# A fused pre-norm graph-attention layer: hand-synchronised five-engine pipeline over 128 column chunks with split-half accumulation

A Trainium2 kernel in raw Bass, reviewed for correctness before it was run.

## The reference

~~~python
import numpy as np
import jax
import jax.numpy as jnp
def _softmax(x, axis=-1):
    return jax.nn.softmax(x, axis=axis)
def _gelu(x):
    return jax.nn.gelu(x, approximate=True)
def _silu(x):
    return jax.nn.silu(x)
def _sigmoid(x):
    return jax.nn.sigmoid(x)
def _layernorm(x, axis=-1, eps=1e-5):
    m = jnp.mean(x, axis=axis, keepdims=True)
    v = jnp.var(x, axis=axis, keepdims=True)
    return (x - m) / jnp.sqrt(v + eps)
def _scatter_add(tgt, idx, src, axis=0):
    return tgt.at[idx].add(src)
def _segment_sum(src, seg, n):
    return jax.ops.segment_sum(src, seg, n)
kernel_name = 'mk_adj_preln_d1_adj_256_011546'
def setup_inputs(seed: int = 0):
    np.random.seed(seed)
    _w = jnp.asarray
    def _rec_inputs():
        import jax
        import jax.numpy as jnp
        _gk = jax.random.key(seed)
        x = -0.0005207 + 1.001 * jax.random.normal(jax.random.fold_in(_gk, 1), (8, 2048, 256), jnp.float32)
        _a = jax.random.bernoulli(jax.random.fold_in(_gk, 2), 0.00195312, (8, 2048, 2048))
        adj = _a.astype(jnp.int32)
        return x, adj
    x, adj = _rec_inputs()
    def _L0_gnn_setup():
        import jax, jax.numpy as jnp
        import numpy as np
        ALPHA = 0.2
        MASK_FILL = -9000000000000000.0
        key = jax.random.key(seed)
        k1, k2, k3, k4 = jax.random.split(key, 4)
        bs, N, fin, fout = (4, 2048, 256, 256)
        h = jax.random.normal(k1, (bs, N, fin), dtype=jnp.float32)
        attn_mask = jax.random.randint(k2, (bs, N, N), 0, 2, dtype=jnp.int32)
        W = jax.random.normal(k3, (fin, fout), dtype=jnp.float32) * 0.0884
        a = jax.random.normal(k4, (2 * fout, 1), dtype=jnp.float32) * 0.105
        return {'h': h, 'attn_mask': attn_mask, 'W': W, 'a': a}
    _L0_gnn_all = _L0_gnn_setup()
    _L0_gnn_in = {k: v for k, v in _L0_gnn_all.items() if k in ('W', 'a', )}
    del _L0_gnn_all
    return {
        "x": x,
        "adj": adj,
        "L0_gnn_W": _L0_gnn_in["W"],
        "L0_gnn_a": _L0_gnn_in["a"],
    }
def reference(x, adj, L0_gnn_W, L0_gnn_a):
    import jax
    import jax.numpy as jnp
    def _L0_gnn_ref(h, attn_mask, W, a):
        import jax, jax.numpy as jnp
        import numpy as np
        ALPHA = 0.2
        MASK_FILL = -9000000000000000.0
        fout = W.shape[1]
        Wh = jnp.einsum('bnf,fo->bno', h, W)
        a1 = a[:fout, 0]
        a2 = a[fout:, 0]
        f1 = Wh @ a1
        f2 = Wh @ a2
        e = f1[:, :, None] + f2[:, None, :]
        e = jnp.where(e >= 0, e, ALPHA * e)
        attention = jnp.where(attn_mask > 0, e, MASK_FILL)
        attention = jax.nn.softmax(attention, axis=1)
        h_prime = jnp.einsum('bij,bjo->bio', attention, Wh)
        return jax.nn.elu(h_prime)
    h = jnp.maximum(_layernorm(x, axis=-1), 0.0)
    x = x + _L0_gnn_ref(h, adj, L0_gnn_W, L0_gnn_a)
    return x
_drawn_inputs = setup_inputs
def setup_inputs(seed=0):
    import zlib
    import numpy as np
    out = dict(_drawn_inputs(seed))
    spreads = {}
    factors = {}
    for name, (base, spread) in spreads.items():
        noise = np.random.default_rng([zlib.crc32(name.encode()), seed]).standard_normal(out[name].shape)
        drawn = base * np.exp(spread * noise) if base else spread * noise
        out[name] = jnp.asarray(drawn.astype(out[name].dtype))
    for name, factor in factors.items():
        out[name] = (out[name] * factor).astype(out[name].dtype)
    return out
~~~

## The kernel

A first version; none has passed the check yet.

The kernel computes layer norm, ReLU, the projection, masked column softmax, aggregation, ELU and the residual add for eight graphs in one software pipeline. Each step handles one 128-column chunk of the adjacency and prepares the projection about sixteen chunks ahead. The lower output rows accumulate directly in four PSUM banks, and the upper rows are kept as fp16 pairs and multiplied later, one row block per step. Values are split into fp16 or bf16 high and low parts so that the matmuls keep near-fp32 accuracy.

~~~python
from contextlib import ExitStack
from math import log
import concourse.bass as bass
from concourse import mybir
ALU = mybir.AluOpType
ACT = mybir.ActivationFunctionType
AX_X = mybir.AxisListType.X
F32 = mybir.dt.float32
F16 = mybir.dt.float16
BF16 = mybir.dt.bfloat16
I32 = mybir.dt.int32
ABSMAX = bass.bass_isa.ReduceOp.absmax
P = 128
ALPHA = 0.2
EPS = 1e-5
NOT_AN_EDGE = 2.0 ** 56
P_BITS = 14
W_TOP = 16.0
def graph_attention(nc, x, adj, W, a, out):
    B, N, F = x.shape
    FO = W.shape[1]
    C = N // P
    HALF = N // 2
    NB = HALF // P
    G = C // 2
    KC = F // P
    FW = FO + 2
    R = 4
    assert F == FO == 256 and C == 16 and NB == 8 and G == 8
    with ExitStack() as ctx:
        def sb(name, shape, dt):
            return ctx.enter_context(nc.sbuf_tensor(name, shape, dt))
        def psum(name, shape, dt):
            return ctx.enter_context(nc.psum_tensor(name, shape, dt))
        def sem(name):
            return ctx.enter_context(nc.semaphore(name))
        raw = sb("raw", [P, 2, C, P], I32)
        neg = sb("neg", [P, 2, C, P], BF16)
        f1_row = sb("f1_row", [P, N], F32)
        f1_row_leaky = sb("f1_row_leaky", [P, N], F32)
        prob = sb("prob", [P, 2, N], F32)
        direct = sb("direct", [P, 2, 2, HALF], F16)
        stored = sb("stored", [P, 2, G, 2, HALF], F16)
        wh = sb("wh", [P, C, FO], F32)
        v = sb("v", [P, C, 2, FO], F16)
        part = sb("part", [P, NB, FO], F32)
        z_direct = sb("z_direct", [P, NB, FO], F32)
        z_st = sb("z_st", [P, R, FO], F32)
        elu = sb("elu", [P, R, FO], F32)
        x_in = sb("x_in", [P, 2, F], F32)
        y = sb("y_st", [P, R, FO], F32)
        xn = sb("xn", [P, 2, F], F32)
        h_t = sb("h_t", [P, 2, 2, KC, P], F16)
        f12 = sb("f12", [P, C, 2], F32)
        f1_rest = sb("f1_rest", [P, 2, C], F32)
        f1_cols = sb("f1_cols", [P, 3, C], BF16)
        f1_parts = sb("f1_parts", [3 * C, P], BF16)
        pick = sb("pick", [3 * C, C, P], BF16)
        ident = sb("ident", [P, P], F32)
        ident_b = sb("ident_b", [P, P], BF16)
        w_flat, w_abs, a_flat, a_abs = (prob[:, 0, i * 512:(i + 1) * 512] for i in range(4))
        w_nat = w_flat.rearrange("p (k o) -> p k o", k=KC)
        a_row = a_flat.rearrange("p (s o) -> p s o", s=2)
        w_cat = prob[:, 1, 0:KC * FW].rearrange("p (k o) -> p k o", k=KC)
        w_hi = sb("w_hi", [P, KC, FW], F16)
        w_lo = sb("w_lo", [P, KC, FW], F16)
        tops = sb("tops", [P, 8], F32)
        stats = sb("stats", [P, 2, 6], F32)
        mv = sb("mv", [P, 2, 2], F32)
        var_eps = sb("var_eps", [P, 2], F32)
        rstd = sb("rstd", [P, 2], F32)
        minus_half = sb("minus_half", [P, 1], F32)
        top = sb("top", [P, 2, 2], F32)
        shift = sb("shift", [P, 2], F32)
        total = sb("total", [P, 2], F32)
        inv_total = sb("inv_total", [P, 2], F32)
        acc = psum("acc", [P, NB, FO], F32)
        acc_st = psum("acc_st", [P, 512], F32)
        tp = psum("tp", [P, 2, 512], F32)
        pre = psum("pre", [P, 512], F32)
        tp_b = [tp[:, h, :].bitcast(BF16) for h in range(2)]
        raw_in = [sem(f"raw_in{i}") for i in range(2)]
        x_in_s = [sem(f"x_in_s{i}") for i in range(2)]
        x_res_in = [sem(f"x_res_in{i}") for i in range(R)]
        y_out = [sem(f"y_out{i}") for i in range(R)]
        w_in = sem("w_in")
        ident_0 = sem("ident_0")
        ident_f = sem("ident_f")
        ident_ready = sem("ident_ready")
        pick_ready = sem("pick_ready")
        const_ready = sem("const_ready")
        set_v = sem("set_v")
        w_max = sem("w_max")
        w_max_all = sem("w_max_all")
        w_ready = sem("w_ready")
        neg_ready = sem("neg_ready")
        tp_ready = sem("tp_ready")
        half_ready = sem("half_ready")
        row_scores = sem("row_scores")
        shift_ready = sem("shift_ready")
        prob_ready = sem("prob_ready")
        hi_direct = sem("hi_direct")
        hi_stored = sem("hi_stored")
        lo_direct = sem("lo_direct")
        lo_stored = sem("lo_stored")
        inv_ready = sem("inv_ready")
        v_hi = sem("v_hi")
        v_ready = sem("v_ready")
        direct_done = sem("direct_done")
        stored_done = sem("stored_done")
        part_ready = sem("part_ready")
        z_stored = sem("z_stored")
        z_direct_ready = sem("z_direct_ready")
        z_neg_ready = sem("z_neg_ready")
        z_exp = sem("z_exp")
        elu_ready = sem("elu_ready")
        y_ready = sem("y_ready")
        stats_s = sem("stats_s")
        mv_s = sem("mv_s")
        var_s = sem("var_s")
        rstd_s = sem("rstd_s")
        xn_ready = sem("xn_ready")
        xt_ready = sem("xt_ready")
        ht_hi = sem("ht_hi")
        ht_ready = sem("ht_ready")
        wh_ps = sem("wh_ps")
        f_ready = sem("f_ready")
        wh_ready = sem("wh_ready")
        f1_chain = sem("f1_chain")
        f1_tp = sem("f1_tp")
        f1_parts_ready = sem("f1_parts_ready")
        f1_piece = sem("f1_piece")
        f1_row_ready = sem("f1_row_ready")
        f1_scaled = sem("f1_scaled")
        passed_dve = sem("passed_dve")
        passed_pool = sem("passed_pool")
        passed_pe = sem("passed_pe")
        passed_sp = sem("passed_sp")
        k_out = tops[:, 5:6]
        k_f = tops[:, 6:7]
        LAST = B * C - 1
        def walk(eng, step):
            for j in range(-1, C):
                step(-1, j, -C + j)
            for j in range(C - 1):
                step(0, j, j)
            with eng.Fori(1, B - 1) as b:
                for j in range(-1, C - 1):
                    step(b, j, C + j)
            for j in range(-1, C):
                step(B - 1, j, LAST + 1 - C + j)
            for j in range(C):
                step(B, j, LAST + 1 + j)
        def chunk(s):
            return 0 <= s <= LAST
        def wait(eng, sem, count):
            if not isinstance(count, int) or count > 0:
                eng.wait_ge(sem, count)
        BEGUN = {**{q + 1: [q] for q in range(7)}, 8: [7, 8], 9: [9, 10], 10: [11], 11: [12], 12: [13], 13: [14, 15]}
        def begun(j, s):
            return BEGUN.get(j, []) if s >= C else []
        def output_rows(b, i):
            r = (NB + i if i < NB else i - NB) * P
            return b - 1, slice(r, r + P)
        def h_prime(i):
            return z_st[:, i % R, :] if i < NB else z_direct[:, i - NB, :]
        block = ctx.enter_context(nc.Block())
        @block.sync
        def _(sp):
            sp.dma_start(w_nat, W.rearrange("(k p) o -> p k o", p=P)).then_inc(w_in, 16)
            sp.dma_start(a_flat,
                         a.rearrange("o one -> one o").to_broadcast([P, 2 * FO])).then_inc(w_in, 16)
            def step(b, j, s):
                t = C * b + j
                if chunk(s + 17):
                    wait(sp, xn_ready, t + 16)
                    c = j + 17
                    sp.dma_start(x_in[:, c % 2, :], x[b + c // C, c % C * P:(c % C + 1) * P, :]
                                 ).then_inc(x_in_s[c % 2], 16)
                if chunk(s + 2):
                    wait(sp, neg_ready, t + 1)
                    c = j + 2
                    sp.dma_start(raw[:, c % 2], adj[b + c // C].rearrange("(c p) j -> p c j", p=P)[
                        :, :, c % C * P:(c % C + 1) * P]).then_inc(raw_in[c % 2], 16)
                for i in begun(j, s):
                    wait(sp, y_out[i % R], 16 * (R * (b - 1) + i // R))
                    sp.sem_inc(passed_sp, 1)
                    bo, rows = output_rows(b, i)
                    sp.dma_start(y[:, i % R, :], x[bo, rows, :]).then_inc(x_res_in[i % R], 16)
                for i in begun(j - 1, s):
                    sp.wait_ge(y_ready, C * (b - 1) + i + 1)
                    bo, rows = output_rows(b, i)
                    sp.dma_start(out[bo, rows, :], y[:, i % R, :]).then_inc(y_out[i % R], 16)
            walk(sp, step)
            for i in range(R):
                sp.wait_ge(y_out[i], 16 * R * B)
        @block.tensor
        def _(pe):
            def step(b, j, s):
                t = C * b + j
                if chunk(s + 15):
                    pe.wait_ge(ht_ready, t + 16)
                    if s == -15:
                        pe.wait_ge(w_ready, 1)
                    h = h_t[:, (j + 15) % 2]
                    terms = [(h_hilo, w, k) for h_hilo, w in ((0, w_hi), (0, w_lo), (1, w_hi)) for k in range(KC)]
                    for m, (part_h, w, k) in enumerate(terms):
                        last = nc.tensor.matmul(pre[:, 0:FW], h[:, part_h, k, :], w[:, k, :],
                                                start=(m == 0), stop=(m == len(terms) - 1))
                    last.then_inc(wh_ps, 1)
                if j == 0 and chunk(s):
                    pe.wait_ge(f1_chain, 5 * (b + 1))
                    wait(pe, half_ready, 2 * t)
                    if s == 0:
                        pe.wait_ge(pick_ready, 1)
                    pe.wait_ge(ident_ready, 1)
                    pe.sem_inc(passed_pe, 1)
                    nc.tensor.transpose(tp_b[0][0:3 * C, 0:P], f1_cols[:].rearrange("p s c -> p (s c)"),
                                        ident_b[:]).then_inc(f1_tp, 1)
                    pe.wait_ge(f1_parts_ready, b + 1)
                    for piece in range(4):
                        if piece >= 2:
                            pe.wait_ge(f1_scaled, 4 * b + piece - 1)
                        for m in range(4):
                            last = nc.tensor.matmul(tp[:, piece % 2, m * P:(m + 1) * P], pick[:, 4 * piece + m, :],
                                                    f1_parts[:], start=True, stop=True)
                        last.then_inc(f1_piece, 1)
                if chunk(s):
                    pe.wait_ge(neg_ready, t + 1)
                    if s == 0:
                        pe.wait_ge(ident_ready, 1)
                    for h in range(2):
                        wait(pe, half_ready, 2 * (t - 1) + h + 1)
                        if j == 0:
                            pe.wait_ge(f1_scaled, 4 * b + 3 + h)
                        for m in range(NB):
                            last = nc.tensor.transpose(tp_b[h][:, m * P:(m + 1) * P], neg[:, j % 2, h * NB + m, :],
                                                       ident_b[:])
                        last.then_inc(tp_ready, 1)
                if G <= s - 1 <= LAST + G:
                    ju = (j - 1) % C
                    q = ju % G
                    group = (ju // G + 1) % 2
                    pe.wait_ge(lo_stored, t - 1 - q)
                    if s - 1 > G:
                        if 1 <= ju <= G:
                            pe.wait_ge(z_stored, G * (b + (j - 1) // C - 1) + ju)
                        elif ju == 0:
                            pe.wait_ge(part_ready, G * (b + (j - 1) // C))
                        else:
                            pe.wait_ge(part_ready, G * (b + (j - 1) // C) + ju - G)
                    for c in range(G):
                        p_st = stored[:, group, c]
                        v_c = v[:, group * G + c]
                        rows = slice(q * P, (q + 1) * P)
                        nc.tensor.matmul(acc_st[:, 0:FO], p_st[:, 0, rows], v_c[:, 0, :], start=(c == 0), stop=False)
                        nc.tensor.matmul(acc_st[:, 0:FO], p_st[:, 0, rows], v_c[:, 1, :], start=False, stop=False)
                        last = nc.tensor.matmul(acc_st[:, 0:FO], p_st[:, 1, rows], v_c[:, 0, :], start=False,
                                                stop=(c == G - 1))
                    last.then_inc(stored_done, 1)
                if chunk(s + 16):
                    pe.wait_ge(xn_ready, t + 17)
                    wait(pe, wh_ready, t + 16)
                    if s == -16:
                        pe.wait_ge(ident_f, 1)
                    for k in range(KC):
                        last = nc.tensor.transpose(pre[:, k * P:(k + 1) * P], xn[:, j % 2, k * P:(k + 1) * P], ident[:])
                    last.then_inc(xt_ready, 1)
                if chunk(s - 1):
                    ju = (j - 1) % C
                    pe.wait_ge(lo_direct, t)
                    pe.wait_ge(v_ready, t)
                    if ju == 0:
                        wait(pe, z_direct_ready, b + (j - 1) // C)
                    p_d = direct[:, ju % 2]
                    for m in range(NB):
                        rows = slice(m * P, (m + 1) * P)
                        nc.tensor.matmul(acc[:, m, :], p_d[:, 0, rows], v[:, ju, 0, :],
                                         start=(ju == 0 and m % 2 == 0), stop=False, skip_group_check=True)
                        nc.tensor.matmul(acc[:, m, :], p_d[:, 0, rows], v[:, ju, 1, :],
                                         start=False, stop=False, skip_group_check=True)
                        last = nc.tensor.matmul(acc[:, m, :], p_d[:, 1, rows], v[:, ju, 0, :],
                                                start=False, stop=(ju == C - 1), skip_group_check=True)
                    last.then_inc(direct_done, 1)
            walk(pe, step)
        @block.scalar
        def _(act):
            def step(b, j, s):
                t = C * b + j
                if j == 0 and chunk(s):
                    for piece in range(4):
                        cols = slice(piece * 512, (piece + 1) * 512)
                        act.wait_ge(f1_piece, 4 * b + piece + 1)
                        nc.scalar.copy(f1_row[:, cols], tp[:, piece % 2, :]).then_inc(f1_row_ready, 1)
                        nc.scalar.mul(f1_row_leaky[:, cols], tp[:, piece % 2, :], ALPHA).then_inc(f1_scaled, 1)
                if chunk(s):
                    act.wait_ge(half_ready, 2 * t + 2)
                    act.wait_ge(shift_ready, t + 1)
                    wait(act, inv_ready, t - 1)
                    nc.scalar.activation(prob[:, j % 2, :], prob[:, j % 2, :], ACT.Exp, scale=-1.0,
                                         bias=shift[:, j % 2:j % 2 + 1],
                                         accum_out=total[:, j % 2:j % 2 + 1]).then_inc(prob_ready, 1)
                if chunk(s):
                    act.wait_ge(prob_ready, t + 1)
                    wait(act, direct_done, t - 1)
                    nc.scalar.copy(direct[:, j % 2, 0, :], prob[:, j % 2, 0:HALF]).then_inc(hi_direct, 1)
                    if j % G == 0:
                        wait(act, stored_done, t - G)
                    nc.scalar.copy(stored[:, j % C // G, j % G, 0, :], prob[:, j % 2, HALF:N]).then_inc(hi_stored, 1)
                if chunk(s + 15):
                    act.wait_ge(wh_ps, t + 16)
                    act.wait_ge(f_ready, t + 16)
                    wait(act, v_ready, t)
                    nc.scalar.activation(wh[:, (j + 15) % C, :], pre[:, 0:FO], ACT.Copy, scale=2.0 ** P_BITS
                                         ).then_inc(wh_ready, 1)
                if j == 1 and s >= C:
                    act.wait_ge(direct_done, C * b)
                    wait(act, elu_ready, C * (b - 1))
                    nc.scalar.activation(z_direct[:].rearrange("p m o -> p (m o)"), acc[:].rearrange("p m o -> p (m o)"),
                                         ACT.Copy, scale=k_out).then_inc(z_direct_ready, 1)
                if chunk(s + 16):
                    act.wait_ge(xt_ready, t + 17)
                    wait(act, wh_ps, t + 15)
                    nc.scalar.activation(h_t[:, j % 2, 0].rearrange("p k c -> p (k c)"), pre[:, 0:F], ACT.Relu
                                         ).then_inc(ht_hi, 1)
                if chunk(s - 1) and s - 1 >= G and (j - 1) % C >= G:
                    act.wait_ge(stored_done, t - G)
                    nc.scalar.activation(part[:, (j - 1) % G, :], acc_st[:, 0:FO], ACT.Copy, scale=k_out
                                         ).then_inc(part_ready, 1)
                for i in begun(j - 1, s):
                    act.wait_ge(z_neg_ready, C * (b - 1) + i + 1)
                    nc.scalar.activation(elu[:, i % R, :], elu[:, i % R, :], ACT.Exp).then_inc(z_exp, 1)
            walk(act, step)
        @block.vector
        def _(dve):
            links = [0]
            def link(ins):
                links[0] += 1
                ins.then_inc(set_v, 1)
                dve.wait_ge(set_v, links[0])
            dve.wait_ge(w_in, 32)
            nc.vector.scalar_tensor_tensor(out=w_abs, in0=w_flat, scalar=-1.0, in1=w_flat, op0=ALU.mult,
                                           op1=ALU.max)
            link(nc.vector.scalar_tensor_tensor(out=a_abs, in0=a_flat, scalar=-1.0, in1=a_flat, op0=ALU.mult,
                                                op1=ALU.max))
            nc.vector.reduce_max(tops[:, 0:1], w_abs, AX_X).then_inc(w_max, 1)
            link(nc.vector.reduce_max(tops[:, 1:2], a_abs, AX_X))
            dve.wait_ge(w_max_all, 1)
            link(nc.vector.tensor_scalar(tops[:, 2:3], tops[:, 1:2], 1e-30, None, ALU.max))
            link(nc.vector.tensor_scalar(tops[:, 3:4], tops[:, 7:8], 1e-30, None, ALU.max))
            link(nc.vector.reciprocal(tops[:, 0:2], tops[:, 2:4]))
            link(nc.vector.tensor_scalar(tops[:, 4:5], tops[:, 1:2], W_TOP, None, ALU.mult))
            link(nc.vector.tensor_scalar(tops[:, 5:6], tops[:, 3:4], 2.0 ** -P_BITS / W_TOP, None, ALU.mult))
            link(nc.vector.tensor_scalar(tops[:, 6:7], tops[:, 3:4], tops[:, 2:3], None, ALU.mult))
            link(nc.vector.tensor_scalar(tops[:, 6:7], tops[:, 6:7], -1.0 / W_TOP, None, ALU.mult))
            link(nc.vector.tensor_scalar(a_flat, a_flat, tops[:, 0:1], None, ALU.mult))
            link(nc.vector.tensor_scalar(w_cat[:, :, 0:FO], w_nat, tops[:, 4:5], None, ALU.mult))
            for k in range(KC):
                for side in range(2):
                    link(nc.vector.tensor_tensor(w_abs[:, 0:FO], w_cat[:, k, 0:FO], a_row[:, side, :], ALU.mult))
                    link(nc.vector.reduce_sum(w_cat[:, k, FO + side:FO + side + 1], w_abs[:, 0:FO], AX_X))
            link(nc.vector.tensor_scalar(w_cat[:, :, FO + 1:FW], w_cat[:, :, FO + 1:FW], 1.0 - ALPHA, None, ALU.mult))
            link(nc.vector.tensor_copy(w_hi[:], w_cat))
            nc.vector.tensor_tensor(w_lo[:], w_cat, w_hi[:], ALU.subtract).then_inc(w_ready, 1)
            def step(b, j, s):
                t = C * b + j
                def take_f():
                    dve.wait_ge(wh_ps, t + 16)
                    nc.vector.tensor_scalar(f12[:, (j + 15) % C, :], pre[:, FO:FW], k_f, None, ALU.mult
                                            ).then_inc(f_ready, 1)
                if j == 0 and chunk(s):
                    take_f()
                    dve.wait_ge(f_ready, t + 16)
                    f1 = f12[:, :, 0]
                    nc.vector.tensor_copy(f1_cols[:, 0, :], f1).then_inc(f1_chain, 1)
                    dve.wait_ge(f1_chain, 5 * b + 1)
                    nc.vector.tensor_tensor(f1_rest[:, 0, :], f1, f1_cols[:, 0, :], ALU.subtract).then_inc(f1_chain, 1)
                    dve.wait_ge(f1_chain, 5 * b + 2)
                    nc.vector.tensor_copy(f1_cols[:, 1, :], f1_rest[:, 0, :]).then_inc(f1_chain, 1)
                    dve.wait_ge(f1_chain, 5 * b + 3)
                    nc.vector.tensor_tensor(f1_rest[:, 1, :], f1_rest[:, 0, :], f1_cols[:, 1, :], ALU.subtract
                                            ).then_inc(f1_chain, 1)
                    dve.wait_ge(f1_chain, 5 * b + 4)
                    nc.vector.tensor_copy(f1_cols[:, 2, :], f1_rest[:, 1, :]).then_inc(f1_chain, 1)
                    dve.wait_ge(f1_tp, b + 1)
                    nc.vector.tensor_copy(f1_parts[:], tp_b[0][0:3 * C, 0:P]).then_inc(f1_parts_ready, 1)
                if chunk(s):
                    if j == 0:
                        dve.wait_ge(f1_scaled, 4 * (b + 1))
                    wait(dve, lo_stored, t - 1)
                    nc.vector.scalar_tensor_tensor(out=prob[:, j % 2, :], in0=f1_row[:], scalar=f12[:, j % C, 1:2],
                                                   in1=f1_row_leaky[:], op0=ALU.add, op1=ALU.min
                                                   ).then_inc(row_scores, 1)
                    dve.wait_ge(row_scores, t + 1)
                    for h in range(2):
                        half = slice(h * HALF, (h + 1) * HALF)
                        dve.wait_ge(tp_ready, 2 * t + h + 1)
                        dve.sem_inc(passed_dve, 1)
                        nc.vector.tensor_tensor_reduce(
                            out=prob[:, j % 2, half], in0=tp_b[h], in1=prob[:, j % 2, half], scale=1.0, scalar=3.0e38,
                            op0=ALU.add, op1=ALU.min, accum_out=top[:, j % 2, h:h + 1]).then_inc(half_ready, 1)
                    dve.wait_ge(half_ready, 2 * t + 2)
                    nc.vector.tensor_scalar(shift[:, j % 2:j % 2 + 1], top[:, j % 2, 0:1], top[:, j % 2, 1:2],
                                            P_BITS * log(2.0), ALU.min, ALU.add).then_inc(shift_ready, 1)
                if chunk(s + 15) and j != 0:
                    take_f()
                if chunk(s - 1):
                    ju = (j - 1) % C
                    p = prob[:, ju % 2, :]
                    dve.wait_ge(hi_direct, t)
                    wait(dve, direct_done, t - 2)
                    nc.vector.tensor_tensor(direct[:, ju % 2, 1, :], p[:, 0:HALF], direct[:, ju % 2, 0, :],
                                            ALU.subtract).then_inc(lo_direct, 1)
                    nc.vector.reciprocal(inv_total[:, ju % 2:ju % 2 + 1], total[:, ju % 2:ju % 2 + 1]
                                         ).then_inc(inv_ready, 1)
                    dve.wait_ge(inv_ready, t)
                    dve.wait_ge(wh_ready, t)
                    if ju % G == 0:
                        wait(dve, stored_done, t - 1 - G)
                    inv = inv_total[:, ju % 2:ju % 2 + 1]
                    nc.vector.tensor_scalar(v[:, ju, 0, :], wh[:, ju, :], inv, None, ALU.mult).then_inc(v_hi, 1)
                    dve.wait_ge(v_hi, t)
                    nc.vector.scalar_tensor_tensor(out=v[:, ju, 1, :], in0=wh[:, ju, :], scalar=inv,
                                                   in1=v[:, ju, 0, :], op0=ALU.mult, op1=ALU.subtract
                                                   ).then_inc(v_ready, 1)
                c = j + 17
                if chunk(s + 17):
                    dve.wait_ge(x_in_s[c % 2], 16 * (C // 2 * b + c // 2 + 1))
                    wait(dve, rstd_s, t + 16)
                    nc.vector.bn_stats(stats[:, c % 2, :], x_in[:, c % 2, :]).then_inc(stats_s, 1)
                    dve.wait_ge(stats_s, t + 18)
                    dve.sem_inc(passed_dve, 1)
                    nc.vector.bn_aggr(mv[:, c % 2, :], stats[:, c % 2, :]).then_inc(mv_s, 1)
                    dve.wait_ge(mv_s, t + 18)
                    nc.vector.tensor_scalar(var_eps[:, c % 2:c % 2 + 1], mv[:, c % 2, 1:2], EPS, None, ALU.add
                                            ).then_inc(var_s, 1)
                if chunk(s + 1):
                    j1 = j + 1
                    dve.wait_ge(raw_in[j1 % 2], 16 * (C // 2 * b + j1 // 2 + 1))
                    wait(dve, tp_ready, 2 * t)
                    nc.vector.tensor_scalar(neg[:, j1 % 2], raw[:, j1 % 2], 0.0, NOT_AN_EDGE, ALU.is_le, ALU.mult
                                            ).then_inc(neg_ready, 1)
                if chunk(s + 17):
                    dve.wait_ge(rstd_s, t + 18)
                    wait(dve, xt_ready, t + 16)
                    nc.vector.tensor_scalar(xn[:, c % 2, :], x_in[:, c % 2, :], mv[:, c % 2, 0:1],
                                            rstd[:, c % 2:c % 2 + 1], ALU.subtract, ALU.mult).then_inc(xn_ready, 1)
                for i in begun(j, s):
                    if i < NB:
                        dve.wait_ge(stored_done, t - G)
                        dve.wait_ge(part_ready, G * (b - 1) + i + 1)
                        nc.vector.scalar_tensor_tensor(out=z_st[:, i % R, :], in0=acc_st[:, 0:FO], scalar=k_out,
                                                       in1=part[:, i, :], op0=ALU.mult, op1=ALU.add
                                                       ).then_inc(z_stored, 1)
                for i in begun(j - 1, s):
                    dve.wait_ge(z_exp, C * (b - 1) + i + 1)
                    nc.vector.scalar_tensor_tensor(out=elu[:, i % R, :], in0=elu[:, i % R, :], scalar=-1.0,
                                                   in1=h_prime(i), op0=ALU.add, op1=ALU.max).then_inc(elu_ready, 1)
                if chunk(s + 16):
                    dve.wait_ge(ht_hi, t + 17)
                    nc.vector.scalar_tensor_tensor(out=h_t[:, j % 2, 1].rearrange("p k c -> p (k c)"), in0=pre[:, 0:F],
                                                   scalar=0.0, in1=h_t[:, j % 2, 0].rearrange("p k c -> p (k c)"),
                                                   op0=ALU.max, op1=ALU.subtract).then_inc(ht_ready, 1)
            walk(dve, step)
        @block.gpsimd
        def _(pool):
            nc.gpsimd.memset(ident[:], 0.0).then_inc(ident_0, 1)
            nc.gpsimd.memset(pick[:], 0.0).then_inc(ident_0, 1)
            nc.gpsimd.memset(minus_half[:], -0.5).then_inc(const_ready, 1)
            pool.wait_ge(ident_0, 2)
            nc.gpsimd.affine_select(out=ident[:], in_=ident[:], compare_op=ALU.not_equal, fill=1.0, base=0,
                                    pattern=[[-1, P]], channel_multiplier=1).then_inc(ident_f, 1)
            for third in range(3):
                pool.wait_ge(ident_0, 2 + third)
                last = nc.gpsimd.affine_select(out=pick[:], in_=pick[:], compare_op=ALU.not_equal, fill=1.0,
                                               base=-C * third, pattern=[[-1, C], [0, P]], channel_multiplier=1)
                last.then_inc(ident_0 if third < 2 else pick_ready, 1)
            pool.wait_ge(ident_f, 1)
            nc.gpsimd.tensor_copy(ident_b[:], ident[:]).then_inc(ident_ready, 1)
            pool.wait_ge(w_max, 1)
            nc.gpsimd.partition_all_reduce(tops[:, 7:8], tops[:, 0:1], P, ABSMAX).then_inc(w_max_all, 1)
            pool.wait_ge(const_ready, 1)
            def step(b, j, s):
                t = C * b + j
                c = j + 17
                if chunk(s + 17):
                    pool.wait_ge(var_s, t + 18)
                    wait(pool, xn_ready, t + 16)
                    nc.gpsimd.tensor_tensor(rstd[:, c % 2:c % 2 + 1], var_eps[:, c % 2:c % 2 + 1], minus_half[:],
                                            ALU.pow).then_inc(rstd_s, 1)
                if chunk(s):
                    st = stored[:, j % C // G, j % G]
                    pool.wait_ge(hi_stored, t + 1)
                    nc.gpsimd.tensor_tensor(st[:, 1, :], prob[:, j % 2, HALF:N], st[:, 0, :], ALU.subtract
                                            ).then_inc(lo_stored, 1)
                for i in begun(j, s):
                    if i < NB:
                        pool.wait_ge(z_stored, G * (b - 1) + i + 1)
                    else:
                        pool.wait_ge(z_direct_ready, b)
                    pool.sem_inc(passed_pool, 1)
                    nc.gpsimd.tensor_scalar(elu[:, i % R, :], h_prime(i), 0.0, -3.0e38, ALU.min, ALU.max
                                            ).then_inc(z_neg_ready, 1)
                for i in begun(j - 1, s):
                    pool.wait_ge(elu_ready, C * (b - 1) + i + 1)
                    pool.wait_ge(x_res_in[i % R], 16 * (R * (b - 1) + i // R + 1))
                    nc.gpsimd.tensor_tensor(y[:, i % R, :], y[:, i % R, :], elu[:, i % R, :], ALU.add
                                            ).then_inc(y_ready, 1)
            walk(pool, step)
def kernel(x, adj, L0_gnn_W, L0_gnn_a):
    import numpy as np
    import concourse.bacc as bacc
    from concourse.bass_utils import run_bass_kernel_spmd
    nc = bacc.Bacc("TRN2", target_bir_lowering=False, num_devices=1)
    arrays, args = {}, []
    for name, value in (("x", x), ("adj", adj), ("W", L0_gnn_W), ("a", L0_gnn_a)):
        value = np.ascontiguousarray(value)
        arrays[f"in_{name}"] = value
        args.append(nc.dram_tensor(f"in_{name}", value.shape, mybir.dt.from_np(value.dtype), kind="ExternalInput").ap())
    y = nc.dram_tensor("out", args[0].shape, F32, kind="ExternalOutput").ap()
    graph_attention(nc, *args, y)
    result = run_bass_kernel_spmd(nc, [arrays], core_ids=[0])
    return result.results[0]["out"]
~~~

## The check

The check is the build for the chip, then a run in the instruction-level simulator with its race detector on. The run must end, and the outputs must be finite and agree with the reference within bounds. The ways it can end:

A. it passes
B. a data race: two accesses to the same memory (SBUF, PSUM or DRAM) that nothing orders, a PSUM bank conflict among them
C. a semaphore race: a wait that different increments can meet, or an increment or clear that is not ordered with a wait and can change what the wait sees
D. deadlock or hang: instructions wait on each other for ever, whether the build finds the cycle, the simulator stops, or the run times out
E. NaN or inf turns up in an output or on the way
F. wrong values: finite, but they differ from the reference by more than the check allows
G. a read of memory that was never written or still holds another tile's data, or an access out of bounds
H. the build refuses the kernel: no space, an operand or instruction that the hardware rules do not allow, or a check of the builder such as low-precision accumulation
I. the chip stops the program with an error

## The review, before the run

**Step numbering.** `walk` gives t = -17..-1, then 0..14, 16b-1..16b+14 for b = 1..6, then 111..127 and 128..143. There is no gap or repeat. Inside the loop `s` is 15..30, so every static guard is true, and the true t + 17 reaches at most 127.

**Bank `pre`.** The projection waits `ht_ready >= t+16`, which DVE gives after its last read. `take_f` waits `wh_ps`, ACT waits `f_ready`, and the `xn` transposes wait `wh_ready >= t+16`. ReLU waits `xt_ready`, and the low part waits `ht_hi`. The three engines are serialised.

**Banks `tp`.** At j = 0 PE waits `half_ready >= 2t`, then `f1_parts_ready`. Pieces 2 and 3 wait `f1_scaled` 4b+1 and 4b+2, and the mask transposes wait 4b+3 and 4b+4. At other steps each half waits for its own previous `half_ready`.

**Bank `acc_st`.** This has the most intricate counts.
- With t-1 = 16β + ju, ju = 0 follows ACT's read of ju = 15 and needs `part_ready` 8β.
- ju = 1..8 need `z_stored` 8(β-1)+ju.
- ju = 9..15 need `part_ready` 8β+ju-8.
- The code gives exactly these. `stored_done` is 1 at t = 9, so `t - G` names this step's group. At t = 129 the wait of 121 equals the increments from steps 9..129.

**Banks `acc`.** Only even m at ju = 0 sets `start`. The Trainium skill's PSUM page says this clears bits over the whole 2 KiB bank, so odd m overwrites first and then adds. ACT reads after `direct_done >= 16b`, and PE restarts only after `z_direct_ready >= b`.

**SBUF reuse.**
- `prob`: `lo_stored >= t-1` covers Pool; Pool's earlier `hi_stored` wait covers ACT.
- `stored` and `v`: the group waits `t-G` and `t-1-G` equal 16b-8 and 16b at the boundaries. PE has already passed `v_ready` in the preceding direct product.
- `wh` slot t-1: `v_ready >= t`.
- `direct`, `h_t`, `xn`, `rstd`, `var_eps`, `neg`, `raw`, `total`, `shift`: each waits for the chunk two back.
- `elu` and `y` have four slots. The tightest spacing in `BEGUN` is two steps (i = 10 against 6, 11 against 7), so the earlier add and store precede reuse.
- Same-engine read-after-write always has a wait. `w_abs` and `f1_row` rely on a later instruction's increment, which is sound with in-order completion.

**DMA semaphores.** Each x, raw, residual and output slot has one transfer in flight. `w_in` is awaited at its total of 32. The final `16 * R * B` = 512 matches 32 stores per slot.

**Deadlock.** Within step t, PE's projection and mask transposes depend on t-1, apart from the closed j = 0 handshake. DVE's scores and v follow, then ACT's `wh` copy, PE's `xn` transposes, ReLU and the ELU chain. Pool issues `rstd` before blocking on later work. SP issues x before waiting for `y_ready`. No cycle appears.

**Space.** SBUF needs about 206,350 bytes per partition against about 212,800 usable. PSUM uses exactly eight banks, and there are about 65 semaphores.

**Values.** f12 holds -f1 and -0.8·f2. `min(F1 + 0.8 F2, 0.2 F1)` differs from the negated leaky score by 0.2·F2, constant per column, which softmax over i removes. A column without edges becomes 2^56 everywhere, so exp(0) = 1 and total = 2048, which is the uniform answer. p is at most about 2^14. v is about 8·wh there, near 2,000, inside fp16. `k_out` undoes both scales. `max(z, exp(min(z,0)) - 1)` is ELU. Stored row blocks map to rows `NB + i`, direct ones to `i - NB`.

**Initialisation.** `pick`, `ident`, every f12 slot and every PSUM column are written before being read.

**Least trust.** Operand acceptance deserves the least: `tensor_tensor_reduce` with a bf16 PSUM input and min accumulator, Pool `ALU.pow`, and many register-valued waits in `Fori`. Next is Pool's `elu` write-after-read, held only by program order. It stays on the same partitions, so each core orders it.

Chances: A 0.60, B 0.11, C 0.04, D 0.05, E 0.02, F 0.06, G 0.02, H 0.09, I 0.01.

Forecast: A

## The result

The version failed with a data race.

~~~text
RaceCondition: Single-core race (core 0)
WRITE(elu) without proper synchronization with prior op READ(elu) which is Pool instruction #469, but this WRITE is only synchronized with Pool instructions through #468.
Prior Instruction I-9041 :  PL TensorTensor wait:S[x_res_in1]>=416 out=[dt.float32@y_st_set+256:[[1024, 128], [1, 256]]] in=[dt.float32@y_st_set+256:[[1024, 128], [1, 256]], dt.float32@elu_set+256:[[1024, 128], [1, 256]]] op=AluOpType.add  update:S[y_ready]++1
Current Instruction I-9057 :  PL TensorScalarPtr out=[dt.float32@elu_set+256:[[1024, 128], [1, 256]]] in=[dt.float32@z_direct_set+256:[[2048, 128], [1, 256]], 0, -300000000000000000000000000000000000000] op0=AluOpType.min reverse0=False op1=AluOpType.max reverse1=False apply_transpose=False is_tensor_scalar_addr=False is_scalar_tensor_tensor=False is_tensor_tensor_scan=False negate_second_output=False  update:S[z_neg_ready]++1
~~~

## The repair

A later version passed the same check. Against the failing version:

~~~diff
--- before.py
+++ after.py
@@ -494,6 +494,7 @@
                     nc.gpsimd.tensor_tensor(st[:, 1, :], prob[:, j % 2, HALF:N], st[:, 0, :], ALU.subtract
                                             ).then_inc(lo_stored, 1)
                 for i in begun(j, s):
+                    wait(pool, y_ready, C * (b - 1) + max(i - R + 1, 0))
                     if i < NB:
                         pool.wait_ge(z_stored, G * (b - 1) + i + 1)
                     else:
~~~

## Why

**Locating the two instructions.** The prior one waits `S[x_res_in1]>=416`. The code computes this as `16 * (R * (b - 1) + i // R + 1)`. 416 / 16 = 26, so 4(b-1) + i // 4 = 25, which gives b = 7 and i // 4 = 1. Slot 1 makes i = 5.

`BEGUN` starts i = 5 at j = 6, and the add runs under `begun(j - 1, s)`, so it runs at b = 7, j = 7. It reads `elu[:, 1, :]`.

The current instruction writes the same slot from `z_direct` offset 256, which is `z_direct[:, 1, :]`. Hence i = 9, which `BEGUN` starts at j = 9.

**What Pool had waited for.** In the loop that issues that write, the only wait for i = 9 is `pool.wait_ge(z_direct_ready, b)`, which ACT increments at j = 1. `y_ready`, the add's own increment, is awaited only by SP.

With b = 7 and j = 7, s + 17 = 136 exceeds 127, so no `rstd` instruction runs. Pool issues `lo_stored`, the `elu` write of i = 6, then the add of i = 5. If the tool numbers these consecutively, the i = 6 write is #468 and the add is #469.

At j = 8 the add of i = 6 waits `elu_ready` >= 16·6 + 7 = 103. DVE's increment follows ACT's `z_exp`, which follows `z_neg_ready`, which #468 raised. Pool is therefore known complete through #468, one instruction short.

At j = 9 `hi_stored` adds nothing newer. Its chain goes back to DVE's `wait(dve, lo_stored, t - 1)`, which is the `lo_stored` of j = 7, and to the `raw_in` load awaited at DVE's j = 8. SP issued that load at its j = 7, before it waited for y_ready of i = 5.

**Why the report does not come before b = 7.** For b = 1 to 6 another route carries the order. SP waits `y_ready` for the adds of step j-1 and issues the `x_in` load at the start of the next step. DVE waits for that load and raises `var_s`, and Pool waits `var_s` before its `rstd`, ahead of the `elu` writes of that step.

That route orders every slot reuse of b = 1 to 6 by accident, since it was placed for layer norm. It vanishes when `chunk(s + 17)` turns false, which is all of b = 7 and b = 8.

At b = 7, i = 8 is still covered: its step also processes i = 7, whose `z_stored` wait follows a `raw_in` load that SP issued after waiting for the add of i = 4. i = 9 comes after the last `z_stored` wait of that output.

**The repair.** The added line is `wait(pool, y_ready, C * (b - 1) + max(i - R + 1, 0))`. For b = 7 and i = 9 it asks for 96 + 6 = 102, exactly the count after the add of i = 5.
- For i >= 4 it covers the add of i - 4, the slot's previous user.
- For i < 4 it asks for all 16 adds of the previous output.

The awaited add always lies in an earlier step of Pool's own program, so the wait cannot block for ever. It states the missing dependency directly and no longer leans on the `x_in` route. No other line changed.

**Not settled.** The tool stopped at the first pair. By the same trace, further pairs also lack an order, among them i = 10 against i = 6 and i = 11 against i = 7 at b = 7, and i = 8 against i = 4 at b = 8. That is not run; the added wait covers them too.

## On a chip

Probably only the checker objects. The Trainium skill's GPSIMD page says each Q7 core serves the same 16 partitions of every instruction and starts the next one when its share is finished, and the stale data it reports concern partitions that another core wrote. Here both elementwise instructions cover all 128 partitions, and five Pool compute instructions lie between them in the code; no chip run is shown.

## The review in hindsight

The review came to the place and then closed it with an argument that the race detector does not accept. It wrote "Pool's `elu` write-after-read, held only by program order. It stays on the same partitions, so each core orders it", ranked this second under least trust, and forecast A with 0.11 on B. The check was stated to include a race detector, and program order on one engine was assumed to satisfy it.

The buffer line said "The tightest spacing in `BEGUN` is two steps (i = 10 against 6, 11 against 7), so the earlier add and store precede reuse". That counts starts. The add runs one step after the start, so i = 6 is added at j = 8 and its slot is overwritten at j = 9. It shows that the add comes earlier in the program, not that a wait covers it.

The line "Same-engine read-after-write always has a wait" tested one hazard direction only. A search for `y_ready` would have shown SP as its only waiter. Asking which waits Pool's `begun(j, s)` loop performs before it writes `elu[:, i % R, :]` for i >= `NB` would have left `z_direct_ready`, raised at j = 1. Following the remaining indirect orders through b = 7, where `chunk(s + 17)` is false, would have shown the gap.

## What to carry to other kernels

When a slot is reused by the engine that last read it, look for a semaphore wait on that read, write-after-read included; this race detector did not accept program order on Pool. If the order comes indirectly through another part of the pipeline, check the drain trips, where that part has stopped issuing and its waits disappear. Measure reuse distance from the slot's last reader, not from when its work began.
